# A change to a kernel

A Trainium2 kernel in raw Bass. Each change is traced through the code before it is run; then its result is given, and at the end why.

## The inputs

From the reference program:

~~~python
kernel_name = 'mk_seq_preln_d1_jaxref_r4_e4cb5b'
~~~

The reference program's inputs, by name, type and shape:

~~~text
L0_attn_x: float32 [8, 1024, 256]
L0_attn_ln1_g: float32 [256]
L0_attn_ln1_b: float32 [256]
L0_attn_ln2_g: float32 [256]
L0_attn_ln2_b: float32 [256]
L0_attn_Wr: float32 [256, 256]
L0_attn_Ww: float32 [256, 256]
L0_attn_Wk: float32 [256, 256]
L0_attn_Wv: float32 [256, 256]
L0_attn_Wo: float32 [256, 256]
L0_attn_time_decay: float32 [256]
L0_attn_time_first: float32 [256]
L0_attn_Wkey: float32 [1024, 256]
L0_attn_Wval: float32 [256, 1024]
L0_attn_Wrec: float32 [256, 256]
L0_ffn_expert_sel: float32 [32, 256]
L0_ffn_keys: float32 [32, 256, 128]
L0_ffn_values: float32 [32, 128, 256]
~~~

## The kernel

This version passes the check below. Parts that the changes do not touch are left out, as marked.

~~~python
from contextlib import ExitStack
import concourse.bass as bass
from concourse import mybir
F32 = mybir.dt.float32
F32R = mybir.dt.float32r
BF16 = mybir.dt.bfloat16
U32 = mybir.dt.uint32
I32 = mybir.dt.int32
ALU = mybir.AluOpType
ACT = mybir.ActivationFunctionType
AX_X = mybir.AxisListType.X
P = 128
LN_EPS = 1e-5
WKV_EPS = 1e-8
B, S, D, F = 8, 1024, 256, 1024
E, DE, TOPK = 32, 128, 4
N = B * S
TILE = 512
NT = N // TILE
J = TILE // P
KD = D // P
KF = F // P
assert S == 2 * TILE and D == 256
ROW = D + TOPK
BLOCK = 256
SUB = BLOCK // P
MAIN = N - TILE
LIST = MAIN + BLOCK
OVERFLOW = E * LIST
EMPTY = OVERFLOW + TOPK * TILE
LIST_ROWS = EMPTY + BLOCK
assert (TOPK + 1) * (MAIN + 1) > N * TOPK
RING = 8
NBLOCKS = -(-((N * TOPK - E) // BLOCK + E) // RING) * RING
OUT_ROWS = N * TOPK
C_IDENT, C_TRI, C_EXPERT, C_LIST, C_OUTROW, C_BLOCK = 0, 128, 256, 288, 320, 336
C_END = C_BLOCK + NBLOCKS
def after(eng, sem, count):
    if isinstance(count, int) and count <= 0:
        return
    eng.wait_ge(sem, count)
def program(nc, x, w_time, w_out, w_rec, w_key, w_val, ln_params, decay_in, sel_in, expert_in,
            consts_in, out, lists, expert_rows, residual):
    with ExitStack() as whole:
        def sem(name):
            return whole.enter_context(nc.semaphore(name))
        def keep(name, shape, dt=F32):
            return whole.enter_context(nc.sbuf_tensor(name, shape, dt))
# ... lines 49 to 52 left out
        full = keep("full", [P, E])
        zeros = keep("zeros", [P, SUB * ROW])
        ones_bf = keep("ones_bf", [P, P], BF16)
        tri_bf = keep("tri_bf", [P, P], BF16)
# ... lines 57 to 64 left out
def mix_phase(nc, mix, sem, g):
# ... lines 66 to 70 left out
    def sb(name, shape, dt=F32):
        return mix.enter_context(nc.sbuf_tensor(name, shape, dt))
# ... lines 73 to 84 left out
    with ExitStack() as setup:
        def st(name, shape, dt=F32):
            return setup.enter_context(nc.sbuf_tensor(name, shape, dt))
# ... lines 88 to 96 left out
        ps_b = setup.enter_context(nc.psum_tensor("ps_b", [P, 2, 512], F32))
# ... lines 98 to 103 left out
        with nc.Block() as block:
            @block.sync
            def _(sp):
                sp.dma_start(ln[:], g["ln_params"]).then_inc(small_loaded, 16)
                sp.dma_start(sel[:], g["sel_in"]).then_inc(small_loaded, 16)
                sp.dma_start(time_decay[:], g["decay_in"]).then_inc(small_loaded, 16)
                sp.dma_start(raw_t[:], g["w_time"]).then_inc(loaded[1], 16)
                sp.dma_start(raw_k[:], g["w_key"]).then_inc(loaded[2], 16)
                sp.dma_start(raw_r[:], g["w_rec"]).then_inc(loaded[5], 16)
                sp.dma_start(raw_o[:], g["w_out"]).then_inc(loaded[4], 16)
                sp.dma_start(raw_v[:], g["w_val"]).then_inc(loaded[3], 16)
                sp.dma_start(consts[:], g["consts_in"]).then_inc(loaded[0], 16)
            @block.tensor
            def _(pe):
                pe.wait_ge(small_loaded, 48)
                pe.wait_ge(loaded[1], 16)
                for m in range(8):
                    for k in range(KD):
                        pe.matmul(ps_b[:, 0, m:m + 1], raw_t[:, m // 2, k, (m % 2) * P:(m % 2 + 1) * P],
                                  ln[:, 1, k:k + 1], start=k == 0, stop=k == KD - 1)
                pe.wait_ge(loaded[2], 16)
                for m in range(KF):
                    for k in range(KD):
                        pe.matmul(ps_b[:, 0, 8 + m:9 + m], raw_k[:, k, m * P:(m + 1) * P],
                                  ln[:, 3, k:k + 1], start=k == 0, stop=k == KD - 1)
                pe.wait_ge(loaded[5], 16)
                for k in range(KD):
                    mm = pe.matmul(ps_b[0:1, 1, 0:D], ln[:, 3, k:k + 1], raw_r[:, k, :],
                                   start=k == 0, stop=k == KD - 1)
                mm.then_inc(bias_done, 1)
            @block.vector
            def _(dve):
                dve.memset(zeros[:], 0.0)
                dve.memset(ones_f[:], 1.0)
                dve.memset(minus_half[:], -0.5).then_inc(setup_v, 1)
                dve.wait_ge(setup_v, 1)
                dve.tensor_copy(ones_bf[:], ones_f[:])
                dve.tensor_copy(ones_row[:], ones_f[0:1, :])
                dve.wait_ge(loaded[0], 16)
                dve.tensor_copy(tri_bf[:], consts[:, C_TRI:C_TRI + P])
                dve.tensor_copy(list_end[:], consts[:, C_LIST:C_LIST + E])
                dve.wait_ge(bias_done, 1)
                dve.tensor_copy(bias_k[:], ps_b[:, 0, 8:16])
                dve.tensor_copy(rec_bias[:], ps_b[0:1, 1, 0:D])
                dve.tensor_copy(bias_t[:], ps_b[:, 0, 0:8]).then_inc(setup_v, 1)
                dve.wait_ge(setup_v, 2)
                dve.tensor_scalar(bias_t[:, 2:4], bias_t[:, 2:4], 0.5, None, ALU.mult)
                dve.tensor_copy(rec_bias_hi[:], rec_bias[:]).then_inc(setup_v, 1)
                dve.wait_ge(setup_v, 3)
                dve.tensor_tensor(rec_bias_lo[:], rec_bias[:], rec_bias_hi[:].bitcast(F32), ALU.subtract)
                for raw, gain, width in ((raw_t, 0, D), (raw_k, 2, F), (raw_r, 2, D)):
                    for k in range(KD):
                        part = raw[:, :, k, :] if raw is raw_t else raw[:, k, :]
                        ins = dve.tensor_scalar(part, part, ln[:, gain, k:k + 1], None, ALU.mult)
                    ins.then_inc(folded, 1)
                dve.wait_ge(loaded[3], 16)
                dve.tensor_scalar(raw_v[:], raw_v[:], 0.5, None, ALU.mult).then_inc(folded, 1)
                for n, (hi, lo, raw) in enumerate(((wt_hi, wt_lo, raw_t), (wk_hi, wk_lo, raw_k),
                                                   (wr_hi, wr_lo, raw_r), (wo_hi, wo_lo, raw_o),
                                                   (wv_hi, wv_lo, raw_v))):
                    dve.wait_ge(split_hi, n + 1)
                    dve.tensor_tensor(lo[:], raw[:], hi[:].bitcast(F32), ALU.subtract)
            @block.scalar
            def _(act):
                act.wait_ge(small_loaded, 48)
                act.activation(decay[:], time_decay[:], ACT.Exp)
                for n, (hi, raw) in enumerate(((wt_hi, raw_t), (wk_hi, raw_k), (wr_hi, raw_r),
                                               (wo_hi, raw_o), (wv_hi, raw_v))):
                    if raw is raw_o:
                        act.wait_ge(loaded[4], 16)
                    else:
                        act.wait_ge(folded, n + 1 if n < 3 else n)
                    act.activation(hi[:], raw[:], ACT.Copy).then_inc(split_hi, 1)
# ... lines 177 to 193 left out
    rows = sb("rows", [P, 2, J, ROW])
# ... lines 195 to 211 left out
    out_row = sb("out_row", [P, J, TOPK])
    expert = sb("expert", [P, J, TOPK])
    full_before = sb("full_before", [P, E])
    shift = sb("shift", [P, E])
    over = sb("over", [P, J, E])
    ps = mix.enter_context(nc.psum_tensor("ps", [P, 8, 512], F32))
    TR, PR, VAL, MISC = 0, 2, 4, 6
    def per(n):
        return [sem(s) for s in n.split()]
# ... lines 221 to 242 left out
    def settled_on(eng, s, count):
        if isinstance(count, int):
            eng.wait_ge(s, count)
        else:
            with eng.register() as value:
                eng.reg_mov(value, count)
                eng.wait_ge(setup_v, 1)
                eng.wait_ge(s, value)
    def landed(eng, sems, p, pair, back, each=1):
        after(eng, sems[(p - back) % 2], 16 * each * (pair + (p - back) // 2 + 1))
    STEPS = NT + 3
    def stages(t):
        if not isinstance(t, int):
            return True, True, True, True, True
        return t < NT, 1 <= t <= NT, 2 <= t <= NT + 1, t + 1 < NT, 3 <= t <= NT + 2
    def run(eng, step):
        for t in range(4):
            step(t, t % 2, t // 2)
        with eng.Fori(2, NT // 2 - 1) as pair:
            step(2 * pair, 0, pair)
            step(2 * pair + 1, 1, pair)
        for t in range(NT - 2, STEPS):
            step(t, t % 2, t // 2)
    with nc.Block() as block:
        @block.sync
        def _(sp):
            sp.dma_start(x_sb[:, 0], x[0:TILE, :].rearrange("(j p) d -> p j d", p=P)).then_inc(x_loaded[0], 16)
            for row in range(OVERFLOW, LIST_ROWS, BLOCK):
                sp.dma_start(lists[row:row + BLOCK, :].rearrange("(p s) c -> p (s c)", p=P),
                             zeros[:]).then_inc(area_cleared, 16)
            def step(t, p, pair):
                has_t, has_u, has_v, has_next, _ = stages(t)
                if has_next:
                    after(sp, xx_ready, t)
                    sp.dma_start(x_sb[:, 1 - p], x[bass.ds((t + 1) * TILE, TILE), :]
                                 .rearrange("(j p) d -> p j d", p=P)).then_inc(x_loaded[1 - p], 16)
                if has_v:
                    after(sp, x1_ready, t - 1)
                    sp.dma_start(residual[bass.ds((t - 2) * TILE, TILE), :]
                                 .rearrange("(j p) d -> p j d", p=P), xp[:, p]).then_inc(x1_stored[p], 16)
            run(sp, step)
            for stored in x1_stored:
                sp.wait_ge(stored, 16 * NT // 2)
        @block.tensor
        def _(pe):
            def transposes(dst, src, k, ready):
                for j in range(J):
                    mm = pe.transpose(ps[:, dst + k, j * P:(j + 1) * P], src[:, j, k * P:(k + 1) * P], ident)
                mm.then_inc(ready, 1)
            def passes(bank, w_parts, x_parts, n_k, ready):
                (w_hi, w_lo), (x_hi, x_lo) = w_parts, x_parts
                last = 3 * n_k - 1
                n = 0
                for k in range(n_k):
                    for w, m in ((w_hi, x_hi), (w_hi, x_lo), (w_lo, x_hi)):
                        mm = pe.matmul(bank, w(k), m(k), start=n == 0, stop=n == last)
                        n += 1
                mm.then_inc(ready, 1)
            def t1(tile, q):
                after(pe, xn1_ready, tile + 1)
                after(pe, xn2t_ready, 2 * tile - 2)
                after(pe, rank_used, tile - 3)
                for k in range(KD):
                    transposes(TR, xn1[:, q], k, t1_ready)
            def step(t, p, pair):
                has_t, has_u, has_v, has_next, _ = stages(t)
                U, V = t - 1, t - 2
# ... lines 310 to 432 left out
        def _(act):
            def hi1(tile):
                for k in range(KD):
                    act.wait_ge(t1_ready, 2 * tile + k + 1)
                    act.activation(xn1t_hi[:, k, :], ps[:, TR + k, :], ACT.Copy).then_inc(hi1_ready, 1)
            def step(t, p, pair):
                has_t, has_u, has_v, has_next, _ = stages(t)
                U, V = t - 1, t - 2
                if isinstance(t, int) and t == 0:
                    hi1(t)
                if has_t:
                    for m in range(KD):
                        act.wait_ge(proj_ready, 8 * t + m + 1)
                        act.activation(u[:, m, :], ps[:, PR + m, :], ACT.Exp,
                                       bias=bias_t[:, m:m + 1]).then_inc(u_ready, 1)
                    for m in range(KD):
                        act.wait_ge(proj_ready, 8 * t + m + 3)
                        act.activation(th_r[:, m, :], ps[:, PR + m, :], ACT.Tanh, scale=0.5,
                                       bias=bias_t[:, 2 + m:3 + m]).then_inc(thr_ready, 1)
                    for m in range(KD):
                        act.wait_ge(ku_ready, 2 * t + m + 1)
                        act.activation(den[:, m, :], u[:, m, :], ACT.Exp,
                                       bias=bias_t[:, 4 + m:5 + m]).then_inc(e_ready, 1)
                if has_u:
                    for k in range(KD):
                        act.wait_ge(t2_ready, 2 * U + k + 1)
                        act.activation(xn2t_hi[:, k, :], ps[:, TR + k, :], ACT.Copy).then_inc(hi2_ready, 1)
                def square(m):
                    act.wait_ge(kr_ready, KF * U + m + 1)
                    after(act, klo_ready, KF * U + m - 1)
                    act.activation(ksq[:, m % 2, :], kr[:, m % 2, :], ACT.Square).then_inc(ksq_ready, 1)
                    act.activation(k_hi[:, m, :], kr[:, m % 2, :], ACT.Square).then_inc(khi_ready, 1)
                for m in range(KF + 1):
                    if has_u and m < KF:
                        act.wait_ge(key_ready, KF * U + m + 1)
                        if m >= 2:
                            act.wait_ge(khi_ready, KF * U + m - 1)
                        act.activation(kr[:, m % 2, :], ps[:, PR + m % 2, :], ACT.Relu,
                                       bias=bias_k[:, m:m + 1]).then_inc(kr_ready, 1)
                    if has_u and m > 0:
                        square(m - 1)
                    if has_v and m == 5:
                        for k in range(KD):
                            act.wait_ge(t3_ready, 2 * V + k + 1)
                            act.activation(x3t[:, k, :], ps[:, MISC + k, :], ACT.Copy).then_inc(x3t_ready, 1)
                if has_v:
                    act.wait_ge(logits_ready, V + 1)
                    after(act, mask_ready, V)
                    act.activation(eg[:], ps[:, PR, 0:J * E].rearrange("p (j e) -> p j e", j=J), ACT.Exp,
                                   scale=-1.0).then_inc(eg_ready, 1)
                if has_u:
                    act.wait_ge(rec_ready, U + 1)
                    if has_v:
                        act.wait_ge(x1_ready, V + 1)
                    for h in range(2):
                        ins = act.activation(th_c[:, 2 * h:2 * h + 2, :],
                                             ps[:, MISC + h, :].rearrange("p (j d) -> p j d", j=2),
                                             ACT.Tanh, scale=0.5)
                    ins.then_inc(thc_ready, 1)
                if has_next:
                    hi1(t + 1)
                if has_t:
                    for m in range(KD):
                        act.wait_ge(yprod_ready, 2 * t + m + 1)
                        act.activation(y_hi[:, m, :], th_r[:, m, :], ACT.Copy).then_inc(yhi_ready, 1)
            run(act, step)
        @block.vector
        def _(dve):
            def settled(s, n):
                settled_on(dve, s, n)
            def ln_stats(n, src, tile):
                for j in range(J):
                    ins = dve.bn_stats(stats[:, n, j, :], src[:, j, :])
                ins.then_inc(stats_ready[n], 1)
            def ln_aggr(n, tile):
                settled(stats_ready[n], tile + 1)
                for j in range(J):
                    ins = dve.bn_aggr(mv[:, n, j, :], stats[:, n, j, :])
                ins.then_inc(mv_ready[n], 1)
            def ln_apply(n, dst, src, tile, ready):
                dve.wait_ge(rs_ready[n], tile + 1)
                for j in range(J):
                    ins = dve.tensor_scalar(dst[:, j, :], src[:, j, :], mv[:, n, j, 0:1], rs[:, n, j:j + 1],
                                            ALU.subtract, ALU.mult)
                ins.then_inc(ready, 1)
            def lo1(tile):
                for k in range(KD):
                    dve.wait_ge(hi1_ready, 2 * tile + k + 1)
                    dve.tensor_tensor(xn1t_lo[:, k, :], ps[:, TR + k, :], xn1t_hi[:, k, :].bitcast(F32),
                                      ALU.subtract).then_inc(xn1t_ready, 1)
            def first_norm_stats(tile, q):
                ln_stats(0, x_sb[:, q], tile)
                ln_aggr(0, tile)
            def step(t, p, pair):
                has_t, has_u, has_v, has_next, _ = stages(t)
                U, V = t - 1, t - 2
# ... lines 529 to 558 left out
                if has_t:
                    for m in range(KD):
                        dve.wait_ge(u_ready, 2 * t + m + 1)
                        dve.wait_ge(proj_ready, 8 * t + m + 5)
                        dve.tensor_tensor(u[:, m, :], ps[:, PR + m, :], u[:, m, :],
                                          ALU.subtract).then_inc(ku_ready, 1)
                if has_v:
                    dve.wait_ge(x1_ready, V + 1)
# ... lines 567 to 575 left out
                if has_u:
                    for k in range(KD):
                        dve.wait_ge(hi2_ready, 2 * U + k + 1)
                        dve.tensor_tensor(xn2t_lo[:, k, :], ps[:, TR + k, :], xn2t_hi[:, k, :].bitcast(F32),
                                          ALU.subtract).then_inc(xn2t_ready, 1)
                if has_v:
                    landed(dve, scattered, p, pair, 4, J * TOPK)
                    ln_apply(2, rows[:, p, :, 0:D], xp[:, p], V, x3_ready)
                def k_rest(m):
                    if has_u:
                        dve.wait_ge(ksq_ready, KF * U + m + 1)
                        dve.wait_ge(khi_ready, KF * U + m + 1)
                        dve.tensor_tensor(k_lo[:, m, :], ksq[:, m % 2, :], k_hi[:, m, :].bitcast(F32),
                                          ALU.subtract).then_inc(klo_ready, 1)
                def scan(which, buf, m, before, ready):
                    if not has_t:
                        return
                    dve.wait_ge(before, 2 * t + m + 1)
                    if p == 1:
                        dve.wait_ge(carry_ready, t + 1)
                    dve.tensor_tensor_scan(buf[:, m, :], decay[:, m:m + 1].broadcast_to([P, TILE]),
                                           buf[:, m, :], 0.0 if p == 0 else carry[:, which, m:m + 1],
                                           ALU.mult, ALU.add).then_inc(ready, 1)
                def save_carry(which, buf, ready):
                    if has_t and p == 0:
                        dve.wait_ge(ready, 2 * t + 2)
                        dve.tensor_copy(carry[:, which, :], buf[:, :, TILE - 1]).then_inc(carry_ready, 1)
# ... lines 603 to 636 left out
                if has_t:
                    for m in range(KD):
                        dve.wait_ge(yhi_ready, 2 * t + m + 1)
                        dve.tensor_tensor(y_lo[:, m, :], th_r[:, m, :], y_hi[:, m, :].bitcast(F32),
                                          ALU.subtract).then_inc(y_ready, 1)
                if has_v:
                    route_slots(t, p, pair, V)
            RS = 7
            def route(t, p, pair, V):
                def after_route(n):
                    dve.wait_ge(route_step, RS * V + n)
                dve.wait_ge(eg_ready, V + 1)
                dve.tensor_scalar(eg[:], eg[:], 1.0, None, ALU.add).then_inc(route_step, 1)
                after_route(1)
                dve.reciprocal(gate[:], eg[:]).then_inc(route_step, 1)
                settled(route_step, RS * V + 2)
                for j in range(J):
                    ins = dve.max(top8[:, j, :], gate[:, j, :])
                ins.then_inc(route_step, 1)
                settled(route_step, RS * V + 3)
                for j in range(J):
                    ins = dve.max_index(top8_at[:, j, :], top8[:, j, :], gate[:, j, :])
                ins.then_inc(route_step, 1)
                dve.tensor_copy(gates[:, bass.ds(V * J, J), :], top8[:, :, 0:TOPK])
                after_route(4)
                dve.tensor_copy(expert[:], top8_at[:, :, 0:TOPK]).then_inc(route_step, 1)
                after_route(5)
                dve.scalar_tensor_tensor(rows[:, p, :, D:ROW], expert[:], float(OUT_ROWS), out_row[:],
                                         ALU.mult, ALU.add).then_inc(route_step, 1)
                after_route(6)
                dve.tensor_scalar(out_row[:], out_row[:], float(TILE * TOPK), None, ALU.add)
                after(dve, placed_ready, V)
                dve.tensor_tensor(
                    chosen[:].rearrange("p (j k) e -> p j k e", j=J),
                    consts[:, C_EXPERT:C_EXPERT + E].unsqueeze(1).unsqueeze(1).broadcast_to([P, J, TOPK, E]),
                    expert[:].unsqueeze(3).broadcast_to([P, J, TOPK, E]),
                    ALU.is_equal).then_inc(route_step, 1)
                after_route(7)
                with nc.allow_low_precision(reason="counts of 0 and 1 are exact"):
                    dve.tensor_reduce(mask[:], chosen[:].rearrange("p (j k) e -> p j e k", j=J), AX_X,
                                      ALU.add).then_inc(mask_ready, 1)
            def route_slots(t, p, pair, V):
# ... lines 679 to 683 left out
                dve.tensor_tensor(list_end[:], ps[:, TR, J * E:(J + 1) * E], list_end[:],
                                  ALU.add).then_inc(rank_used, 1)
                if isinstance(t, int) and V == NT - 1:
                    overflow()
                dve.wait_ge(placed_ready, V + 1)
                dve.tensor_reduce(slot_f[:], chosen[:], AX_X, ALU.add).then_inc(place_summed, 1)
                dve.wait_ge(place_summed, V + 1)
                landed(dve, scattered, p, pair, 4, J * TOPK)
                dve.tensor_copy(slot[:, p, :], slot_f[:]).then_inc(slot_ready, 1)
            def overflow():
                n = [0]
                def chained(ins):
                    n[0] += 1
                    ins.then_inc(over_step, 1)
                    dve.wait_ge(over_step, n[0])
# ... lines 699 to 718 left out
        def _(pool):
            def ln_scale(n, tile):
                settled_on(pool, mv_ready[n], tile + 1)
                pool.tensor_scalar(ln_a[:, n, :], mv[:, n, :, 1], LN_EPS, 1.0, ALU.add,
                                   ALU.mult).then_inc(ln_step[n], 1)
                pool.wait_ge(ln_step[n], tile + 1)
                pool.tensor_tensor(rs[:, n, :], ln_a[:, n, :], minus_half[:], ALU.pow).then_inc(rs_ready[n], 1)
# ... lines 726 to 744 left out
            def scatter(t, q, part):
                W = t - 3
                if isinstance(W, int) and W == NT - 1:
                    pool.wait_ge(area_cleared, 16 * (LIST_ROWS - OVERFLOW) // BLOCK)
                if part == 0:
                    settled_on(pool, slot_ready, W + 1)
                j = part
                for k in range(TOPK):
                    pool.indirect_dma_start(
                        lists, bass.IndirectOffsetOnAxis(ap=slot[:, q, j * TOPK + k:j * TOPK + k + 1], axis=0),
                        rows[:, q, j, :], None).then_inc(scattered[q], 16)
            def step(t, p, pair):
                has_t, has_u, has_v, has_next, has_w = stages(t)
                U, V = t - 1, t - 2
                if isinstance(t, int) and t == 0:
                    ln0_scale(t, 0)
                if has_u:
                    ln_scale(1, U)
                    pool.wait_ge(xn2_ready, U + 1)
                    pool.tensor_tensor(xp[:, 1 - p], xp[:, 1 - p], x_sb[:, 1 - p], ALU.add).then_inc(xx_ready, 1)
                if has_w:
                    scatter(t, 1 - p, 0)
                if has_v:
                    ln_scale(2, V)
                if has_w:
                    scatter(t, 1 - p, 1)
                if has_t:
                    for m in range(KD):
                        settled_on(pool, den_ready, 2 * t + m + 1)
                        pool.tensor_scalar(u[:, m, :], den[:, m, :], WKV_EPS, 2.0, ALU.add,
                                           ALU.mult).then_inc(den2_ready, 1)
                if has_next:
                    ln0_scale(t + 1, 1 - p)
                if has_w:
                    scatter(t, 1 - p, 2)
                if has_t:
                    for m in range(KD):
                        pool.wait_ge(thn_ready, 2 * t + m + 1)
                        pool.wait_ge(rden_ready, 2 * t + m + 1)
                        pool.tensor_tensor(th_r[:, m, :], th_r[:, m, :], u[:, m, :],
                                           ALU.mult).then_inc(yprod_ready, 1)
                if has_w:
                    scatter(t, 1 - p, 3)
                if has_v:
                    pool.wait_ge(place_ready, V + 1)
                    if isinstance(t, int) and V == NT - 1:
                        pool.wait_ge(over_done, 1)
                    pool.tensor_tensor(chosen[:].rearrange("p (j k) e -> p j k e", j=J),
                                       chosen[:].rearrange("p (j k) e -> p j k e", j=J),
                                       place[:].unsqueeze(2).broadcast_to([P, J, TOPK, E]),
                                       ALU.mult).then_inc(placed_ready, 1)
# ... lines 796 to 798 left out
def expert_phase(nc, scope, sem, g):
# ... lines 800 to 802 left out
    lists, expert_rows = g["lists"], g["expert_rows"]
    def sb(name, shape, dt=F32):
        return scope.enter_context(nc.sbuf_tensor(name, shape, dt))
    def sems(name, n):
        return [sem(f"{name}_{i}") for i in range(n)]
    W = KD * DE + D
    LOADS = 8
    w = sb("w", [P, E, 2, W], F32R)
    keys = sb("keys", [P, RING, 2, KD * DE], F32R)
    plan_expert = sb("plan_expert", [P, NBLOCKS], I32)
    plan_row = sb("plan_row", [P, NBLOCKS], I32)
    plan_mark = sb("plan_mark", [P, NBLOCKS])
    fill_row = sb("fill_row", [P, E], I32)
    blocks_i = sb("blocks_i", [P, E], I32)
    blocks = sb("blocks", [P, E])
    upto = sb("upto", [P, E])
    diag = sb("diag", [E, 3, E])
    column = sb("column", [E, 3])
    passed = sb("passed", [E, NBLOCKS], BF16)
    spread = sb("spread", [E, 2, P], BF16)
    pe_, pb, pf, pt, pr = (sb(f"plan_{n}", [P, NBLOCKS]) for n in "ebftr")
    xr = sb("xr", [P, RING, SUB, ROW])
    xt_hi, xt_lo = (sb(f"xt_{h}", [P, 2, KD, BLOCK], F32R) for h in ("hi", "lo"))
    h_hi, h_lo = (sb(f"h_{h}", [P, 2, BLOCK], F32R) for h in ("hi", "lo"))
    mark = sb("mark", [P, SUB, TOPK])
    mark_far = sb("mark_far", [P, SUB, TOPK])
    dest = sb("dest", [P, RING, SUB], U32)
    y = sb("y", [P, RING, SUB, D])
    ps = scope.enter_context(nc.psum_tensor("ps2", [P, 8, 512], F32))
    XT, H, Y, PLAN = 0, 2, 4, 6
    filled, plan_step, plan_counts, plan_ready, whi_ready, w_ready = (
        sem(n) for n in "filled plan_step plan_counts plan_ready whi_ready w_ready".split())
    weights_loaded = sems("weights_loaded", LOADS)
    rows_loaded = sems("rows_loaded", RING)
    sent = sems("sent", RING)
    (xt_done, keys_ready, h_done, y_done, xhi_ready, x_ready, hhi_ready, h_ready, ycopy_ready, mark_step,
     dest_ready) = (sem(n) for n in ("xt_done keys_ready h_done y_done xhi_ready x_ready hhi_ready "
                                     "h_ready ycopy_ready mark_step dest_ready").split())
    def loop(eng, step, drain=0):
        for i in range(RING):
            step(i, i, 0)
        with eng.Fori(1, NBLOCKS // RING) as ring:
            for r in range(RING):
                step(RING * ring + r, r, ring)
        for i in range(NBLOCKS, NBLOCKS + drain):
            step(i, i % RING, i // RING)
    def settled_on(eng, s, n, also=None):
        if isinstance(n, int):
            eng.wait_ge(s, n)
            if also:
                eng.wait_ge(also, n)
        else:
            with eng.register() as value:
                eng.reg_mov(value, n)
                eng.wait_ge(plan_ready, 1)
                eng.wait_ge(s, value)
                if also:
                    eng.wait_ge(also, value)
    def part(n):
        return slice(n * (E // LOADS), (n + 1) * (E // LOADS))
    with nc.Block() as block:
        @block.sync
        def _(sp):
            for n in range(LOADS):
                sp.dma_start(w[:, part(n), 1, :].bitcast(F32), g["expert_in"][:, part(n), :]).then_inc(weights_loaded[n], 16)
            sp.wait_ge(plan_counts, 1)
            with sp.Fori(0, E) as e:
                row = sp.value_load(fill_row[0:1, bass.ds(e, 1)], min_val=0, max_val=OVERFLOW - BLOCK)
                sp.dma_start(lists[bass.ds(row, BLOCK), :].rearrange("(p s) c -> p (s c)", p=P),
                             zeros[:]).then_inc(filled, 16)
            sp.wait_ge(filled, 16 * E)
            sp.wait_ge(plan_ready, 1)
            def step(i, r, ring):
                after(sp, xt_done, i - RING + 1)
                after(sp, mark_step, 3 * (i - RING) + 1)
                row = sp.value_load(plan_row[0:1, bass.ds(i, 1)], min_val=0, max_val=LIST_ROWS - BLOCK)
                sp.dma_start(xr[:, r], lists[bass.ds(row, BLOCK), :].rearrange("(p s) c -> p s c", p=P)
                             ).then_inc(rows_loaded[r], 16)
            loop(sp, step)
        @block.tensor
        def _(pe):
            pe.wait_ge(plan_counts, 2)
            for n, lhs in enumerate((ones_bf[0:E, :], spread[:, 0, :], spread[:, 1, :])):
                mm = pe.matmul(ps[:, PLAN + n // 2, (n % 2) * 256:(n % 2) * 256 + NBLOCKS], lhs, passed[:],
                               start=True, stop=True)
            mm.then_inc(plan_counts, 1)
            pe.wait_ge(plan_ready, 1)
            pe.wait_ge(w_ready, LOADS)
            def step(i, r, ring):
                if not isinstance(i, int) or i < NBLOCKS:
                    pe.wait_ge(rows_loaded[r], 16 * (ring + 1))
                    after(pe, x_ready, i - 1)
                    for k in range(KD):
                        for s in range(SUB):
                            mm = pe.transpose(ps[:, XT + r % 2, k * BLOCK + s * P:k * BLOCK + (s + 1) * P],
                                              xr[:, r, s, k * P:(k + 1) * P], ident)
                    mm.then_inc(xt_done, 1)
                q = (r - 1) % 2
                if not isinstance(i, int) or 1 <= i <= NBLOCKS:
                    pe.wait_ge(keys_ready, i)
                    pe.wait_ge(x_ready, i)
                    after(pe, h_ready, i - 2)
                    n = 0
                    for k in range(KD):
                        for part_, m in ((0, xt_hi), (0, xt_lo), (1, xt_hi)):
                            mm = pe.matmul(ps[:, H + q, 0:BLOCK],
                                           keys[:, (r - 1) % RING, part_, k * DE:(k + 1) * DE],
                                           m[:, q, k, :], start=n == 0, stop=n == 3 * KD - 1)
                            n += 1
                    mm.then_inc(h_done, 1)
                q = (r - 2) % 2
                if not isinstance(i, int) or i >= 2:
                    e = pe.value_load(plan_expert[0:1, bass.ds(i - 2, 1)], min_val=0, max_val=E - 1)
                    pe.wait_ge(h_ready, i - 1)
                    after(pe, ycopy_ready, i - 3)
                    v_hi, v_lo = (w[:, bass.ds(e, 1), h, KD * DE:].rearrange("p a w -> p (a w)") for h in (0, 1))
                    for s in range(SUB):
                        cols = ps[:, Y + q, s * D:(s + 1) * D]
                        c = slice(s * P, (s + 1) * P)
                        pe.matmul(cols, h_hi[:, q, c], v_hi, start=True, stop=False)
                        pe.matmul(cols, h_hi[:, q, c], v_lo, start=False, stop=False)
                        mm = pe.matmul(cols, h_lo[:, q, c], v_hi, start=False, stop=True)
                    mm.then_inc(y_done, 1)
            loop(pe, step, drain=2)
        @block.scalar
        def _(act):
            for n in range(LOADS):
                act.wait_ge(weights_loaded[n], 16)
                act.activation(w[:, part(n), 0, :], w[:, part(n), 1, :].bitcast(F32), ACT.Copy).then_inc(whi_ready, 1)
            def step(i, r, ring):
                q = r % 2
                if not isinstance(i, int) or i < NBLOCKS:
                    act.wait_ge(xt_done, i + 1)
                    after(act, h_done, i - 1)
                    act.activation(xt_hi[:, q].rearrange("p k b -> p (k b)"), ps[:, XT + q, :],
                                   ACT.Copy).then_inc(xhi_ready, 1)
                q = (r - 1) % 2
                if not isinstance(i, int) or 1 <= i <= NBLOCKS:
                    act.wait_ge(h_done, i)
                    after(act, y_done, i - 2)
                    act.activation(h_hi[:, q, :], ps[:, H + q, 0:BLOCK], ACT.Relu).then_inc(hhi_ready, 1)
                q = (r - 2) % 2
                if not isinstance(i, int) or i >= 2:
                    b = (r - 2) % RING
                    act.wait_ge(y_done, i - 1)
                    after(act, sent[b], 16 * SUB * (ring - 1 if r >= 2 else ring - 2) + 16 * SUB)
                    act.activation(y[:, b].rearrange("p s d -> p (s d)"), ps[:, Y + q, :],
                                   ACT.Copy).then_inc(ycopy_ready, 1)
            loop(act, step, drain=2)
        @block.vector
        def _(dve):
            n = [0]
            def chained(ins):
                n[0] += 1
                ins.then_inc(plan_step, 1)
                dve.wait_ge(plan_step, n[0])
            chained(dve.tensor_scalar(upto[:], count[:], float(MAIN), None, ALU.min))
            dve.tensor_tensor(fill_row[:], upto[:], consts[:, C_LIST:C_LIST + E], ALU.add).then_inc(plan_counts, 1)
            dve.wait_ge(plan_counts, 1)
            chained(dve.tensor_scalar(blocks_i[:], count[:], float(BLOCK - 1), None, ALU.add))
            chained(dve.tensor_scalar(blocks_i[:], blocks_i[:], BLOCK.bit_length() - 1, None,
                                      ALU.logical_shift_right))
            chained(dve.tensor_copy(blocks[:], blocks_i[:]))
            chained(dve.tensor_tensor_scan(upto[:], zeros[:, 0:E], blocks[:], 0.0, ALU.add, ALU.add))
            for c, row in enumerate((upto, blocks, full)):
                chained(dve.tensor_tensor(diag[:, c, :], row[0:E, :], ident[0:E, 0:E], ALU.mult))
            chained(dve.tensor_reduce(column[:], diag[:], AX_X, ALU.add))
            dve.tensor_scalar(passed[:], consts[0:E, C_BLOCK:C_END], column[:, 0:1], None, ALU.is_ge)
            dve.tensor_scalar(spread[:, 0, :], ones_bf[0:E, :], column[:, 1:2], None, ALU.mult)
            dve.tensor_scalar(spread[:, 1, :], ones_bf[0:E, :], column[:, 2:3], None,
                              ALU.mult).then_inc(plan_counts, 1)
            dve.wait_ge(plan_counts, 3)
            dve.tensor_copy(pe_[:], ps[:, PLAN, 0:NBLOCKS])
            dve.tensor_tensor(pb[:], consts[:, C_BLOCK:C_END], ps[:, PLAN, 256:256 + NBLOCKS], ALU.subtract)
            chained(dve.tensor_copy(pf[:], ps[:, PLAN + 1, 0:NBLOCKS]))
            chained(dve.tensor_scalar(plan_mark[:], pe_[:], 1.0, float(OUT_ROWS), ALU.add, ALU.mult))
            chained(dve.tensor_scalar(plan_expert[:], pe_[:], float(E - 1), None, ALU.min))
            chained(dve.tensor_scalar(pt[:], pe_[:], float(LIST), None, ALU.mult))
            chained(dve.scalar_tensor_tensor(pr[:], pb[:], float(BLOCK), pt[:], ALU.mult, ALU.add))
            chained(dve.scalar_tensor_tensor(pt[:], pf[:], float(TILE), pt[:], ALU.mult, ALU.subtract))
            chained(dve.tensor_scalar(pt[:], pt[:], float(OVERFLOW - MAIN), None, ALU.add))
            chained(dve.scalar_tensor_tensor(pt[:], pb[:], float(MAIN // BLOCK), pt[:], ALU.is_ge, ALU.mult))
            chained(dve.tensor_tensor(pr[:], pr[:], pt[:], ALU.add))
            chained(dve.tensor_scalar(pt[:], pr[:], -1.0, float(EMPTY), ALU.mult, ALU.add))
            chained(dve.scalar_tensor_tensor(pt[:], pe_[:], float(E), pt[:], ALU.is_ge, ALU.mult))
            dve.tensor_tensor(plan_row[:], pr[:], pt[:], ALU.add).then_inc(plan_ready, 1)
            for m in range(LOADS):
                dve.wait_ge(whi_ready, m + 1)
                dve.tensor_tensor(w[:, part(m), 1, :], w[:, part(m), 1, :].bitcast(F32),
                                  w[:, part(m), 0, :].bitcast(F32),
                                  ALU.subtract).then_inc(w_ready, 1)
            dve.wait_ge(plan_ready, 1)
            dve.wait_ge(w_ready, LOADS)
            def step(i, r, ring):
                q = r % 2
                if not isinstance(i, int) or i < NBLOCKS:
                    e = dve.value_load(plan_expert[0:1, bass.ds(i, 1)], min_val=0, max_val=E - 1)
                    dve.wait_ge(rows_loaded[r], 16 * (ring + 1))
                    after(dve, dest_ready, i)
                    dve.tensor_scalar(mark[:], xr[:, r, :, D:ROW], plan_mark[:, bass.ds(i, 1)], None,
                                      ALU.subtract).then_inc(mark_step, 1)
                    after(dve, h_done, i - RING + 1)
                    dve.tensor_copy(keys[:, r], w[:, bass.ds(e, 1), :, 0:KD * DE].rearrange(
                        "p a h w -> p (a h) w").bitcast(F32)).then_inc(keys_ready, 1)
                    dve.wait_ge(xhi_ready, i + 1)
                    dve.tensor_tensor(xt_lo[:, q].rearrange("p k b -> p (k b)"), ps[:, XT + q, :],
                                      xt_hi[:, q].rearrange("p k b -> p (k b)").bitcast(F32),
                                      ALU.subtract).then_inc(x_ready, 1)
                    dve.wait_ge(mark_step, 3 * i + 1)
                    dve.tensor_scalar(mark_far[:], mark[:], 0.0, float(2 * E * OUT_ROWS), ALU.is_lt,
                                      ALU.mult).then_inc(mark_step, 1)
                qh = (r - 1) % 2
                if not isinstance(i, int) or 1 <= i <= NBLOCKS:
                    dve.wait_ge(hhi_ready, i)
                    dve.scalar_tensor_tensor(h_lo[:, qh, :], ps[:, H + qh, 0:BLOCK], 0.0,
                                             h_hi[:, qh, :].bitcast(F32), ALU.max, ALU.subtract
                                             ).then_inc(h_ready, 1)
                if not isinstance(i, int) or i < NBLOCKS:
                    dve.wait_ge(mark_step, 3 * i + 2)
                    dve.tensor_tensor(mark[:], mark[:], mark_far[:], ALU.add).then_inc(mark_step, 1)
                    after(dve, sent[r], 16 * SUB * ring)
                    dve.wait_ge(mark_step, 3 * i + 3)
                    dve.tensor_reduce(dest[:, r, :], mark[:], AX_X, ALU.min).then_inc(dest_ready, 1)
            loop(dve, step, drain=1)
        @block.gpsimd
        def _(pool):
            def step(i, r, ring):
                settled_on(pool, ycopy_ready, i + 1, dest_ready)
                for s in range(SUB):
                    pool.indirect_dma_start(
                        expert_rows, bass.IndirectOffsetOnAxis(ap=dest[:, r, s:s + 1], axis=0), y[:, r, s, :],
                        None, bounds_check=OUT_ROWS - 1, oob_is_err=False).then_inc(sent[r], 16)
            loop(pool, step)
            for r in range(RING):
                pool.wait_ge(sent[r], 16 * SUB * NBLOCKS // RING)
def combine_phase(nc, scope, sem, g):
    gates, expert_rows, residual, out = g["gates"], g["expert_rows"], g["residual"], g["out"]
    GROUPS = 2
    STEPS = N // P // GROUPS
    DEPTH = 8
    ye = scope.enter_context(nc.sbuf_tensor("ye", [P, DEPTH, GROUPS, TOPK, D], F32))
    resid = scope.enter_context(nc.sbuf_tensor("resid", [P, DEPTH, GROUPS, D], F32))
# ... lines 1045 to 1047 left out
    with nc.Block() as block:
        def loop(eng, step):
            for i in range(DEPTH):
                step(i, i, 0)
            with eng.Fori(1, STEPS // DEPTH) as ring:
                for r in range(DEPTH):
                    step(DEPTH * ring + r, r, ring)
        @block.sync
        def _(sp):
            def step(i, r, ring):
                tokens = GROUPS * P
                after(sp, sum_step, TOPK * (i - DEPTH + 1))
                sp.dma_start(ye[:, r], expert_rows[bass.ds(i * (tokens * TOPK), tokens * TOPK), :]
                             .rearrange("(g p k) d -> p g k d", p=P, k=TOPK)).then_inc(ye_loaded[r], 16)
                after(sp, stored[r], 16 * ring)
                sp.dma_start(resid[:, r], residual[bass.ds(i * tokens, tokens), :]
                             .rearrange("(g p) d -> p g d", p=P)).then_inc(ye_loaded[r], 16)
            loop(sp, step)
        @block.vector
        def _(dve):
            def step(i, r, ring):
                dve.wait_ge(ye_loaded[r], 32 * (ring + 1))
                for k in range(TOPK):
                    after(dve, sum_step, TOPK * i + k)
                    for j in range(GROUPS):
                        ins = dve.scalar_tensor_tensor(
                            resid[:, r, j, :], ye[:, r, j, k, :],
                            gates[:, bass.ds(i * GROUPS + j, 1), k:k + 1].rearrange("p a b -> p (a b)"),
                            resid[:, r, j, :], ALU.mult, ALU.add)
                    ins.then_inc(sum_step, 1)
            loop(dve, step)
        @block.scalar
        def _(act):
            def step(i, r, ring):
                act.wait_ge(sum_step, TOPK * (i + 1))
                act.dma_start(out[bass.ds(i * (GROUPS * P), GROUPS * P), :].rearrange("(g p) d -> p g d", p=P),
                              resid[:, r]).then_inc(stored[r], 16)
            loop(act, step)
            for r in range(DEPTH):
                act.wait_ge(stored[r], 16 * STEPS // DEPTH)
def kernel(**inputs):
    import numpy as np
    import concourse.bacc as bacc
    from concourse.bass_utils import run_bass_kernel_spmd
    a = {n.removeprefix("L0_attn_").removeprefix("L0_ffn_"): np.asarray(v) for n, v in inputs.items()}
    def rows_first(w, k):
        return w.T.reshape(k, P, -1).transpose(1, 0, 2)
    consts = np.zeros((P, C_END), np.float32)
    p = np.arange(P)
    consts[:, C_IDENT:C_IDENT + P] = np.eye(P)
    consts[:, C_TRI:C_TRI + P] = p[:, None] < p[None, :]
    consts[:, C_EXPERT:C_EXPERT + E] = np.arange(E)
    consts[:, C_LIST:C_LIST + E] = np.arange(E) * LIST
    consts[:, C_OUTROW:C_OUTROW + J * TOPK] = ((np.arange(J)[None, :, None] * P + p[:, None, None]) * TOPK
                                              + np.arange(TOPK) + OUT_ROWS).reshape(P, -1)
    consts[:, C_BLOCK:C_END] = np.arange(NBLOCKS)
    laid = {
        "x": a["x"].reshape(N, D),
        "w_time": np.stack([rows_first(a[n], KD) for n in ("Ww", "Wr", "Wk", "Wv")], axis=1),
        "w_out": rows_first(a["Wo"], KD),
        "w_rec": rows_first(a["Wrec"], KD),
        "w_key": rows_first(a["Wkey"], KD),
        "w_val": rows_first(a["Wval"], KF),
        "ln_params": np.stack([a[n].reshape(KD, P).T for n in ("ln1_g", "ln1_b", "ln2_g", "ln2_b")], axis=1),
        "decay_in": a["time_decay"].reshape(KD, P).T,
        "sel_in": rows_first(a["expert_sel"], KD),
        "expert_in": np.concatenate([a["keys"].reshape(E, KD, P, DE).transpose(2, 0, 1, 3).reshape(P, E, KD * DE),
                                     a["values"].transpose(1, 0, 2)], axis=2),
        "consts_in": consts,
# ... lines 1117 to 1119 left out
    for name, v in laid.items():
        arrays[f"in_{name}"] = np.ascontiguousarray(v)
        args[name] = nc.dram_tensor(f"in_{name}", v.shape, mybir.dt.from_np(v.dtype), kind="ExternalInput").ap()
    args["out"] = nc.dram_tensor("out_dram", (N, D), F32, kind="ExternalOutput").ap()
    args["lists"] = nc.dram_tensor("lists", (LIST_ROWS, ROW), F32, kind="Internal").ap()
    args["expert_rows"] = nc.dram_tensor("expert_rows", (N * TOPK, D), F32, kind="Internal").ap()
    args["residual"] = nc.dram_tensor("residual", (N, D), F32, kind="Internal").ap()
    program(nc, **args)
    r = run_bass_kernel_spmd(nc, [arrays], core_ids=[0])
    return r.results[0]["out_dram"].reshape(B, S, D)
~~~

## The check

Each version is built for the chip and then run in the instruction-level simulator with its race detector on. The run must end, and the outputs must be finite and agree with the reference within bounds. A version can fail by a data race, a semaphore race, a deadlock, NaN or inf, wrong values, a read of memory that it has not written, or a refusal by the build. The simulator fills memory that was never written with NaN and refuses most reads of bytes that still belong to an earlier tile.

## Change 1, to the kernel above

~~~diff
--- before.py
+++ after.py
@@ -33,6 +33,7 @@
 RING = 8
 NBLOCKS = -(-((N * TOPK - E) // BLOCK + E) // RING) * RING
 OUT_ROWS = N * TOPK
+SPACED = 2 * OUT_ROWS
 C_IDENT, C_TRI, C_EXPERT, C_LIST, C_OUTROW, C_BLOCK = 0, 128, 256, 288, 320, 336
 C_END = C_BLOCK + NBLOCKS
 def after(eng, sem, count):
@@ -661,7 +662,7 @@
                 after_route(4)
                 dve.tensor_copy(expert[:], top8_at[:, :, 0:TOPK]).then_inc(route_step, 1)
                 after_route(5)
-                dve.scalar_tensor_tensor(rows[:, p, :, D:ROW], expert[:], float(OUT_ROWS), out_row[:],
+                dve.scalar_tensor_tensor(rows[:, p, :, D:ROW], expert[:], float(SPACED), out_row[:],
                                          ALU.mult, ALU.add).then_inc(route_step, 1)
                 after_route(6)
                 dve.tensor_scalar(out_row[:], out_row[:], float(TILE * TOPK), None, ALU.add)
@@ -825,7 +826,6 @@
     xt_hi, xt_lo = (sb(f"xt_{h}", [P, 2, KD, BLOCK], F32R) for h in ("hi", "lo"))
     h_hi, h_lo = (sb(f"h_{h}", [P, 2, BLOCK], F32R) for h in ("hi", "lo"))
     mark = sb("mark", [P, SUB, TOPK])
-    mark_far = sb("mark_far", [P, SUB, TOPK])
     dest = sb("dest", [P, RING, SUB], U32)
     y = sb("y", [P, RING, SUB, D])
     ps = scope.enter_context(nc.psum_tensor("ps2", [P, 8, 512], F32))
@@ -835,9 +835,9 @@
     weights_loaded = sems("weights_loaded", LOADS)
     rows_loaded = sems("rows_loaded", RING)
     sent = sems("sent", RING)
-    (xt_done, keys_ready, h_done, y_done, xhi_ready, x_ready, hhi_ready, h_ready, ycopy_ready, mark_step,
+    (xt_done, keys_ready, h_done, y_done, xhi_ready, x_ready, hhi_ready, h_ready, ycopy_ready, mark_ready,
      dest_ready) = (sem(n) for n in ("xt_done keys_ready h_done y_done xhi_ready x_ready hhi_ready "
-                                     "h_ready ycopy_ready mark_step dest_ready").split())
+                                     "h_ready ycopy_ready mark_ready dest_ready").split())
     def loop(eng, step, drain=0):
         for i in range(RING):
             step(i, i, 0)
@@ -874,7 +874,7 @@
             sp.wait_ge(plan_ready, 1)
             def step(i, r, ring):
                 after(sp, xt_done, i - RING + 1)
-                after(sp, mark_step, 3 * (i - RING) + 1)
+                after(sp, mark_ready, i - RING + 1)
                 row = sp.value_load(plan_row[0:1, bass.ds(i, 1)], min_val=0, max_val=LIST_ROWS - BLOCK)
                 sp.dma_start(xr[:, r], lists[bass.ds(row, BLOCK), :].rearrange("(p s) c -> p s c", p=P)
                              ).then_inc(rows_loaded[r], 16)
@@ -897,6 +897,8 @@
                             mm = pe.transpose(ps[:, XT + r % 2, k * BLOCK + s * P:k * BLOCK + (s + 1) * P],
                                               xr[:, r, s, k * P:(k + 1) * P], ident)
                     mm.then_inc(xt_done, 1)
+                if not isinstance(i, int) or i >= 2:
+                    e = pe.value_load(plan_expert[0:1, bass.ds(i - 2, 1)], min_val=0, max_val=E - 1)
                 q = (r - 1) % 2
                 if not isinstance(i, int) or 1 <= i <= NBLOCKS:
                     pe.wait_ge(keys_ready, i)
@@ -912,7 +914,6 @@
                     mm.then_inc(h_done, 1)
                 q = (r - 2) % 2
                 if not isinstance(i, int) or i >= 2:
-                    e = pe.value_load(plan_expert[0:1, bass.ds(i - 2, 1)], min_val=0, max_val=E - 1)
                     pe.wait_ge(h_ready, i - 1)
                     after(pe, ycopy_ready, i - 3)
                     v_hi, v_lo = (w[:, bass.ds(e, 1), h, KD * DE:].rearrange("p a w -> p (a w)") for h in (0, 1))
@@ -975,7 +976,7 @@
             dve.tensor_copy(pe_[:], ps[:, PLAN, 0:NBLOCKS])
             dve.tensor_tensor(pb[:], consts[:, C_BLOCK:C_END], ps[:, PLAN, 256:256 + NBLOCKS], ALU.subtract)
             chained(dve.tensor_copy(pf[:], ps[:, PLAN + 1, 0:NBLOCKS]))
-            chained(dve.tensor_scalar(plan_mark[:], pe_[:], 1.0, float(OUT_ROWS), ALU.add, ALU.mult))
+            chained(dve.tensor_scalar(plan_mark[:], pe_[:], 1.0, float(SPACED), ALU.add, ALU.mult))
             chained(dve.tensor_scalar(plan_expert[:], pe_[:], float(E - 1), None, ALU.min))
             chained(dve.tensor_scalar(pt[:], pe_[:], float(LIST), None, ALU.mult))
             chained(dve.scalar_tensor_tensor(pr[:], pb[:], float(BLOCK), pt[:], ALU.mult, ALU.add))
@@ -993,35 +994,36 @@
                                   ALU.subtract).then_inc(w_ready, 1)
             dve.wait_ge(plan_ready, 1)
             dve.wait_ge(w_ready, LOADS)
+            expert = {}
+            def load_expert(i, r):
+                expert[r] = dve.value_load(plan_expert[0:1, bass.ds(i, 1)], min_val=0, max_val=E - 1)
             def step(i, r, ring):
-                q = r % 2
-                if not isinstance(i, int) or i < NBLOCKS:
-                    e = dve.value_load(plan_expert[0:1, bass.ds(i, 1)], min_val=0, max_val=E - 1)
+                q, qh = r % 2, (r - 1) % 2
+                a_block = not isinstance(i, int) or i < NBLOCKS
+                if a_block:
+                    if r == 0:
+                        load_expert(i, r)
+                    after(dve, h_done, i - RING + 1)
+                    dve.tensor_copy(keys[:, r], w[:, bass.ds(expert[r], 1), :, 0:KD * DE].rearrange(
+                        "p a h w -> p (a h) w").bitcast(F32)).then_inc(keys_ready, 1)
                     dve.wait_ge(rows_loaded[r], 16 * (ring + 1))
                     after(dve, dest_ready, i)
-                    dve.tensor_scalar(mark[:], xr[:, r, :, D:ROW], plan_mark[:, bass.ds(i, 1)], None,
-                                      ALU.subtract).then_inc(mark_step, 1)
-                    after(dve, h_done, i - RING + 1)
-                    dve.tensor_copy(keys[:, r], w[:, bass.ds(e, 1), :, 0:KD * DE].rearrange(
-                        "p a h w -> p (a h) w").bitcast(F32)).then_inc(keys_ready, 1)
-                    dve.wait_ge(xhi_ready, i + 1)
-                    dve.tensor_tensor(xt_lo[:, q].rearrange("p k b -> p (k b)"), ps[:, XT + q, :],
-                                      xt_hi[:, q].rearrange("p k b -> p (k b)").bitcast(F32),
-                                      ALU.subtract).then_inc(x_ready, 1)
-                    dve.wait_ge(mark_step, 3 * i + 1)
-                    dve.tensor_scalar(mark_far[:], mark[:], 0.0, float(2 * E * OUT_ROWS), ALU.is_lt,
-                                      ALU.mult).then_inc(mark_step, 1)
-                qh = (r - 1) % 2
+                    dve.tensor_scalar(mark[:], xr[:, r, :, D:ROW], plan_mark[:, bass.ds(i, 1)], 0.0,
+                                      ALU.subtract, ALU.max).then_inc(mark_ready, 1)
                 if not isinstance(i, int) or 1 <= i <= NBLOCKS:
                     dve.wait_ge(hhi_ready, i)
                     dve.scalar_tensor_tensor(h_lo[:, qh, :], ps[:, H + qh, 0:BLOCK], 0.0,
                                              h_hi[:, qh, :].bitcast(F32), ALU.max, ALU.subtract
                                              ).then_inc(h_ready, 1)
-                if not isinstance(i, int) or i < NBLOCKS:
-                    dve.wait_ge(mark_step, 3 * i + 2)
-                    dve.tensor_tensor(mark[:], mark[:], mark_far[:], ALU.add).then_inc(mark_step, 1)
+                if a_block:
+                    dve.wait_ge(xhi_ready, i + 1)
+                    dve.tensor_tensor(xt_lo[:, q].rearrange("p k b -> p (k b)"), ps[:, XT + q, :],
+                                      xt_hi[:, q].rearrange("p k b -> p (k b)").bitcast(F32),
+                                      ALU.subtract).then_inc(x_ready, 1)
+                    if r < RING - 1:
+                        load_expert(i + 1, r + 1)
                     after(dve, sent[r], 16 * SUB * ring)
-                    dve.wait_ge(mark_step, 3 * i + 3)
+                    dve.wait_ge(mark_ready, i + 1)
                     dve.tensor_reduce(dest[:, r, :], mark[:], AX_X, ALU.min).then_inc(dest_ready, 1)
             loop(dve, step, drain=1)
         @block.gpsimd
@@ -1099,7 +1101,7 @@
     consts[:, C_EXPERT:C_EXPERT + E] = np.arange(E)
     consts[:, C_LIST:C_LIST + E] = np.arange(E) * LIST
     consts[:, C_OUTROW:C_OUTROW + J * TOPK] = ((np.arange(J)[None, :, None] * P + p[:, None, None]) * TOPK
-                                              + np.arange(TOPK) + OUT_ROWS).reshape(P, -1)
+                                              + np.arange(TOPK) + SPACED).reshape(P, -1)
     consts[:, C_BLOCK:C_END] = np.arange(NBLOCKS)
     laid = {
         "x": a["x"].reshape(N, D),
~~~

### Trace

1. The hunks in diff order.
   - A constant `SPACED = 2 * OUT_ROWS` is added, which is 65536.
   - `route`: the mark written into `rows[:, p, :, D:ROW]` uses `SPACED` as the expert factor.
   - Expert phase: the `mark_far` buffer is removed, and semaphore `mark_step` is renamed `mark_ready`, with one increment per block where there were three.
   - SP: the wait on the mark becomes `i - RING + 1`.
   - PE: `value_load` of `plan_expert[i - 2]` moves ahead of the H matmuls.
   - DVE plan: `plan_mark` uses `SPACED`.
   - DVE step: the `keys` copy goes first. The mark becomes one `tensor_scalar` with subtract and then max with 0.0. `h_lo` comes before `xt_lo`, and the expert register is loaded one block ahead.
   - Host: `C_OUTROW` is offset by `SPACED`.

2. Encoding. `out_row` starts at `(j*128 + p)*TOPK + k + SPACED` and grows by `TILE * TOPK` = 2048 per tile. The stored mark is therefore `(e+1)*65536 + idx`, with idx from 0 to 32767. `plan_mark` is `(pe_+1)*65536`. Do the three scales agree? Route, plan and host all use `SPACED`. The largest value is near 33*65536 = 2162688, below 2^24, so fp32 holds it exactly.

3. Semaphores after the rename. DVE block i increments `mark_ready` once, so block i brings it to i+1. The reduce waits on `i + 1`. SP refills slot r for block i after `i - 7`, the count after block i-8, the previous user of that slot. At i=8 SP waits for 1, and at i=159 for 152. Does any removed increment leave a wait behind? The waits on `3 * i + 1`, `+2` and `+3` are removed along with their increments, and every printed use carries the new name. This closes.

4. Hazard on `mark`. The next block's write follows `after(dve, dest_ready, i)`, which counts i finished reduces. The reduce of block i follows `dve.wait_ge(mark_ready, i + 1)`. Both same-engine dependencies carry semaphores, as the Trainium skill's VectorE page says a read-after-write needs.

5. Moved `keys` copy. Slot r is rewritten after `h_done` reaches i-7, which covers block i-8. The weights are settled by `dve.wait_ge(w_ready, LOADS)`. It no longer sits behind `rows_loaded`, but it reads nothing from `xr`.

6. Can the new DVE order hang? Take i=1.
   - DVE copies keys 1, marks block 1, then waits for `hhi_ready` 1. That needs ACT after `h_done` 1, and PE step 1 issues H after transposing block 1, with `keys_ready` 1 and `x_ready` 1.
   - Both of those were given in DVE step 0. PE's transposes need only `rows_loaded` and `x_ready` at i-1 = 0.
   - Then DVE waits for `xhi_ready` 2. ACT step 1 gives that after `xt_done` 2, before its own wait on `h_done` 1.

   At i=80 the H matmul of block 79 needs `x_ready` 80, given at the end of DVE step 79, and `h_ready` 78, given in DVE step 78. At i=160, the drain step, only `h_lo` runs and `hhi_ready` 160 follows from H of block 159. No cycle is found.

7. Overwrites under the new order. `h_lo[qh]` for block i-1 replaces block i-3. ACT's `after(act, y_done, i - 2)` precedes `hhi_ready` i, so the Y matmuls of i-3 are done. `xt_lo[q]` for block i replaces block i-2. ACT waits for `h_done` i-1 before the `xhi_ready` that DVE awaits. Both are ordered.

8. Registers. In DVE, r=0 loads its own expert. Steps r=0 to 6 load r+1 with index `i + 1`, and r=7 loads nothing. Within each `Fori` trip every `expert[r]` is set before use, and the last index is 159, inside `NBLOCKS` = 160. PE's early load reads `plan_expert[i - 2]`, from 0 to 159, after `plan_ready`, and `e` is used later in the same step under the same guard. These are fine.

9. Legality of the new `tensor_scalar`: SBUF input `xr`, one `[P, 1]` fp32 pointer scalar, one immediate 0.0, and ALU ops subtract and max. Output is SBUF. No rule is broken.

10. Values of the new mark. It is `max((e_row - e_block)*65536 + idx, 0)`. Take a token with idx base 400 and experts 3, 9, 17, 30, in a block of expert 9, assigned at k=1. The raw differences are:
    - expert 3: -393216+400 = -392816, clamped to 0;
    - expert 9: 401;
    - expert 17: 524288+402;
    - expert 30: 1376256+403.

    `tensor_reduce(dest[:, r, :], mark[:], AX_X, ALU.min)` returns 0, not 401. Before the change, the negative entry received `2 * E * OUT_ROWS` = 2097152 through `mark_far`, and the minimum was 401.

11. Could something else still lift the negative entries? `SPACED` widens the gap, but the clamp erases it. The add through `mark_far`, which lifted them before, is gone. So the right row is chosen only when the block's expert is the lowest-numbered of the token's four. About a quarter of the assignments qualify; the other three quarters go to row 0.

12. Padding rows hold zeros. `0 - (e+1)*65536` clamps to 0, and so do all rows of the spare blocks. `bounds_check=OUT_ROWS - 1` previously discarded them, since their marks were far. Row 0 is in bounds, so they are written there.

13. Consequence in combine. `expert_rows` is an `Internal` DRAM tensor, and the printed code writes it only by this indirect DMA. For the token in step 10, rows 401, 402 and 403 get no write. `sp.dma_start(ye[:, r], expert_rows[...])` reads all `tokens * TOPK` rows of each step. The simulator fills unwritten memory with NaN, so the load of `ye` reads NaN. Every token has three such rows, apart from row 0 itself.

14. Side effect: many descriptors and several indirect DMAs in flight, on different `sent[r]`, now write row 0 without order. That is a real overlap in DRAM. Whether the detector resolves run-time indices of an indirect DMA that finely is not shown, so this fault is possible as the first report. The semaphores still count fully, so the run ends.

15. Weighing. Scheduling, registers and semaphores hold. The clamp with max in place of lifting negative marks out of range is certain to misdirect rows on any schedule, leaving most of `expert_rows` at its NaN fill. The forecast is NaN in the combine. Ranked below it are a race on row 0 and a report of unwritten DRAM being read.

Verdict before the run: it produces NaN or inf (chance of passing: 2 in 100).

### Result

The version failed with a data race.

~~~text
RaceCondition: Single-core race (core 0)
WRITE(expert_rows) without proper synchronization with prior op WRITE(expert_rows) that updates sent_0 to 16, but this WRITE only waited on sent_0 >= 0. Both are SDMA packets (numbered per (queue, engine) ring, over the whole run, in the order their producers registered them): prior is packet #256 on SWDGE queue 0 (qPoolDynamic) engine 0; current is packets on SWDGE queue 0 (qPoolDynamic) engines 8,9,10,11,12,13,14,15 (#262 on engine 0): one is a single packet on engine 0 and the other is sprayed over several engines, of which that one is not known to move, alone, the bytes both touch, so no r [cut]
Prior Instruction I-8032 :  PL DMACopy out=[dt.float32@expert_rows_set:[[256, 32768], [1, 256]]] in=[dt.float32@y_set:[[4096, 128], [1, 256]], dt.uint32@dest_set:[[16, 128], [1, 1]], R[Pool_val_32767_8030]] queue=qPoolDynamic mode=Copy oob_is_err=False cce_op=AluOpType.bypass single_packet=False ant_dge_precooked=False  update:S[sent_0]+=16
Current Instruction I-8056 :  PL DMACopy out=[dt.float32@expert_rows_set:[[256, 32768], [1, 256]]] in=[dt.float32@y_set+1536:[[4096, 128], [1, 256]], dt.uint32@dest_set+6:[[16, 128], [1, 1]], R[Pool_val_32767_8054]] queue=qPoolDynamic mode=Copy oob_is_err=False cce_op=AluOpType.bypass single_packet=False ant_dge_precooked=False  update:S[sent_3]+=16
~~~

## Trying a fix

Step 14, resting on steps 10 to 12: the two writes of `expert_rows` are slot 0's first scatter (`sent_0` to 16) and slot 3's (`dest_set+6`, `sent_3`), and they meet at row 0. The message is cut. A repair must make negative differences large, which their magnitude does.

~~~diff
--- before.py
+++ after.py
@@ -1010,5 +1010,5 @@
                     after(dve, dest_ready, i)
                     dve.tensor_scalar(mark[:], xr[:, r, :, D:ROW], plan_mark[:, bass.ds(i, 1)], 0.0,
-                                      ALU.subtract, ALU.max).then_inc(mark_ready, 1)
+                                      ALU.subtract, ALU.abs_max).then_inc(mark_ready, 1)
                 if not isinstance(i, int) or 1 <= i <= NBLOCKS:
                     dve.wait_ge(hhi_ready, i)
~~~

A lower expert's mark becomes at least 65536 - 32767 = 32769, above the bound 32767; a higher expert's and a padding row's are at least 65536. The minimum is thus the own row or is discarded, so destinations stay unique and all rows get written. The risk is that `abs_max`, not used in the printed code, is missing or refused. Spare blocks also reach index 2162688, slightly above the old marks. The remaining order held in the trace, so a pass is likely. Chance of passing: 88 in 100.

The patched version was refused by the build.

~~~text
DOES NOT COMPILE: (TensorScalarPtr: I-7535)Source Kernel "kernel:"File "kernel.py",line 1011 [INTERNAL_ERROR] [NCC_IXCG864] ISA check failed
 6# 0x00005652E0D9359B in bin/walrus_driver
[cut]
~~~

### A second try, on top of the first

The run leaves the first cause standing but untested: the patch fell short at the build, before any simulation. The refused instruction is a `TensorScalarPtr`, so a `tensor_scalar` with a `[P, 1]` scalar. The one such instruction that the patch altered is the mark, whose second operation became `ALU.abs_max`; the unpatched form built and ran. The cut message names no operation, so that this pair of operations is what the ISA check refuses is likely, not shown. A repair can form the magnitude from operations that already build. `scalar_tensor_tensor` with `ALU.mult` by -1.0 and `ALU.max` gives max(-mark, mark). It reads `mark` after the subtraction, so `mark_ready` needs two increments per block, and the waits of SP and DVE must count them. `SPACED` stays, and `mark_far` stays away.

~~~diff
--- before.py
+++ after.py
@@ -875,5 +875,5 @@
             def step(i, r, ring):
                 after(sp, xt_done, i - RING + 1)
-                after(sp, mark_ready, i - RING + 1)
+                after(sp, mark_ready, 2 * (i - RING) + 1)
                 row = sp.value_load(plan_row[0:1, bass.ds(i, 1)], min_val=0, max_val=LIST_ROWS - BLOCK)
                 sp.dma_start(xr[:, r], lists[bass.ds(row, BLOCK), :].rearrange("(p s) c -> p s c", p=P)
@@ -1009,6 +1009,6 @@
                     dve.wait_ge(rows_loaded[r], 16 * (ring + 1))
                     after(dve, dest_ready, i)
-                    dve.tensor_scalar(mark[:], xr[:, r, :, D:ROW], plan_mark[:, bass.ds(i, 1)], 0.0,
-                                      ALU.subtract, ALU.abs_max).then_inc(mark_ready, 1)
+                    dve.tensor_scalar(mark[:], xr[:, r, :, D:ROW], plan_mark[:, bass.ds(i, 1)], None,
+                                      ALU.subtract).then_inc(mark_ready, 1)
                 if not isinstance(i, int) or 1 <= i <= NBLOCKS:
                     dve.wait_ge(hhi_ready, i)
@@ -1024,5 +1024,8 @@
                         load_expert(i + 1, r + 1)
                     after(dve, sent[r], 16 * SUB * ring)
-                    dve.wait_ge(mark_ready, i + 1)
+                    dve.wait_ge(mark_ready, 2 * i + 1)
+                    dve.scalar_tensor_tensor(mark[:], mark[:], -1.0, mark[:], ALU.mult,
+                                             ALU.max).then_inc(mark_ready, 1)
+                    dve.wait_ge(mark_ready, 2 * i + 2)
                     dve.tensor_reduce(dest[:, r, :], mark[:], AX_X, ALU.min).then_inc(dest_ready, 1)
             loop(dve, step, drain=1)
~~~

Block i brings `mark_ready` to 2i+1 once `xr` is read and to 2i+2 once the magnitude is written; SP needs only the first, the reduce both. Other experts' marks are at least 32769 and padding at least 65536, so only the own row is in bounds and no row is written twice. All operations occur in printed code. The remaining risk is an order fault elsewhere that the first race hid, or the larger discarded indices; both weigh little. Chance of passing: 92 in 100.

The patched version passed the check.

The run confirms the patched version as a whole, and no hunk was tested alone; it was not run on a chip. Which operation the build refused in the first try stays unproven. The patch cures the fault: each real assignment reaches its own row, and padding is dropped. It gives up the single-instruction mark, adding one vector operation, one increment and one wait per block. No other printed place needs mending.

## Why change 1 failed

The Trainium skill's DMA page gives the rule: nothing orders DMAs across the 16 engines, and only a completion semaphore at its full count shows that the data has landed. Pool waits for `ycopy_ready` and `dest_ready` before a scatter. Through them block i's scatter is ordered after those of block i-8 and earlier, by the waits of ACT and DVE on `sent`, but not after those of nearer blocks. So two scatters of nearer blocks may not name one row, and the clamp sends padding and most real rows to row 0. Before the change, unique real rows and `mark_far`, which put padding and the marks of lower-numbered experts beyond `bounds_check=OUT_ROWS - 1`, kept them apart.

By the code, a second fault stood behind the race: a row that no scatter writes must not be read in `combine_phase`. A chip would be harmed: row 0 may keep the wrong writer, and other rows are never written (not run).

The trace in hindsight. Steps 10 to 12 found the clamp and the pile-up on row 0, and step 14 named the race. The fault lies in the ranking of steps 14 and 15. Step 14 left it at "is not shown" whether the detector resolves run-time indices, and step 15 put NaN ahead of the race. It did not place the two in time: the scatters run throughout `expert_phase`, whereas `ye` is loaded only in `combine_phase`, so a race on row 0 is met earlier.

The printed wait `settled_on(pool, ycopy_ready, i + 1, dest_ready)` has no `sent` in it, and several slots can be in flight. That showed the overlap to be unordered. The kernel before the change has the same wait, and so has the patched version, which passed without any wait between scatters fewer than eight blocks apart.

The second fault, unwritten rows read in `combine_phase`, follows from the code, but the race ended the run before it could show. The patched version lacks it, since each assignment again reaches its own row.

To carry over. When a change alters how scatter destinations are computed, check that rows meant to be dropped still fall outside the bounds check and that real rows stay unique. Within one scatter the rows inside the bounds check must be unique, since no wait can stand between its writes. If two scatters share a row, look for a completion wait or an explicit drain between them; if there is none, rank that race before any fault in a later phase that reads the result.
